# A change to a kernel

A Trainium2 kernel in raw Bass. Each change is traced through the code before it is run; then its result is given, and at the end why.

## The inputs

From the reference program:

~~~python
kernel_name = 'mk_xattn_ffn_d4_seqx_r8_99d41a'
~~~

The reference program's inputs, by name, type and shape:

~~~text
x: float32 [64, 64, 128]
ctx_1024: float32 [64, 64, 128]
mask_BxS2_bk0: bool [64, 64]
L0_xattn_Wq: float32 [128, 8]
L0_xattn_bq: float32 [8]
L0_xattn_Wout: float32 [128, 128]
L0_xattn_bout: float32 [128]
L0_ffn_Wr: float32 [128, 8]
L0_ffn_W1: float32 [8, 128, 512]
L0_ffn_W2: float32 [8, 512, 128]
L1_xattn_ifgate_w: float32 [16, 384]
L1_xattn_ifgate_b: float32 [16]
L1_xattn_outnorm_w: float32 [128]
L1_ffn_router_w: float32 [8, 128]
L1_ffn_router_b: float32 [8]
L1_ffn_lang_w: float32 [4, 128]
L1_ffn_lang_b: float32 [4]
L1_ffn_w1: float32 [8, 128, 512]
L1_ffn_b1: float32 [8, 512]
L1_ffn_w2: float32 [8, 512, 128]
L1_ffn_b2: float32 [8, 128]
L2_xattn_Wq: float32 [128, 128]
L2_xattn_bq: float32 [128]
L2_xattn_Wk: float32 [128, 128]
L2_xattn_bk: float32 [128]
L2_xattn_Wv: float32 [128, 128]
L2_xattn_bv: float32 [128]
L2_xattn_Wo: float32 [128, 128]
L2_xattn_bo: float32 [128]
L2_ffn_gate_w: float32 [16, 128]
L2_ffn_Wg: float32 [16, 512, 128]
L2_ffn_Wu: float32 [16, 512, 128]
L2_ffn_Wd: float32 [16, 128, 512]
L2_ffn_Sg: float32 [256, 128]
L2_ffn_Su: float32 [256, 128]
L2_ffn_Sd: float32 [128, 256]
L3_xattn_q_w: float32 [128, 128]
L3_xattn_q_b: float32 [128]
L3_xattn_kv_w: float32 [128, 256]
L3_xattn_kv_b: float32 [256]
L3_xattn_proj_w: float32 [128, 128]
L3_xattn_proj_b: float32 [128]
L3_ffn_rw1: float32 [128, 512]
L3_ffn_rb1: float32 [512]
L3_ffn_rw2: float32 [512, 8]
L3_ffn_rb2: float32 [8]
L3_ffn_W1: float32 [8, 128, 512]
L3_ffn_b1: float32 [8, 512]
L3_ffn_W2: float32 [8, 512, 128]
L3_ffn_b2: float32 [8, 128]
~~~

## The kernel

This version passes the check below. Parts that the changes do not touch are left out, as marked.

~~~python
from contextlib import ExitStack
import concourse.bass as bass
from concourse import mybir
STAGES = 8
ALU = mybir.AluOpType
ACT = mybir.ActivationFunctionType
F32 = mybir.dt.float32
I32 = mybir.dt.int32
U8 = mybir.dt.uint8
BF16 = mybir.dt.bfloat16
AX = mybir.AxisListType
P = 128
B, S, D = 64, 64, 128
T = B * S
NT = T // P
CH = 512
NC = T // CH
TPC = CH // P
FF = 512
HS = FF // P
LN_EPS = 1e-5
# ... lines 22 to 28 stand in the diff
class Kernel:
    def __init__(self, nc, ctx, dram):
        self.nc, self.ctx, self.dram, self.sems, self.old_sems = nc, ctx, dram, [], []
        self.x = self.sb("x", [P, NT, D])
        self.xn_rows = self.sb("xn", [P, NT, GROW])
        self.xn = self.xn_rows[:, :, 0:D]
        self.xnT = self.sb("xnT", [P, T])
        self.stats = self.sb("stats", [P, NT, 6])
        self.ctxT = self.sb("ctxT", [P, T])
        self.ident = self.sb("ident", [P, P])
        self.spare = self.sb("spare", [1, 1])
        self.ones = self.sb("ones", [P, P])
        self.psum = ctx.enter_context(nc.psum_tensor("psum", [P, 8 * CH], F32))
        self.bank = [self.psum[:, i * CH:(i + 1) * CH] for i in range(8)]
    def sb(self, name, shape, dt=F32):
        return self.ctx.enter_context(self.nc.sbuf_tensor(name, shape, dt))
    def sem(self, name):
        self.sems.append(self.nc.alloc_semaphore(name=name))
        return self.sems[-1]
    def end_stage(self):
        self.old_sems, self.sems = self.sems, []
# ... lines 50 to 52 left out
    def load_root_table(self):
        self.nc.scalar.activation(self.spare[:], self.zeros[0:1, 0:1], ACT.Sqrt)
    def scratch(self, name, shape):
        return self.nc.dram_tensor(name, shape, F32, kind="Internal").ap()
class Steps:
    def __init__(self, eng, sem):
        self.eng, self.sem, self.n = eng, sem, 0
# ... lines 60 to 63 left out
def flat(ap):
    return ap.rearrange("p a b -> p (a b)")
def tile_stats(k, j):
    return k.nc.vector.bn_stats(k.stats[:, j, :], k.x[:, j, :])
def load_inputs(k):
# ... lines 69 to 72 left out
    k.zeros = k.sb("zeros", [P, XROW])
    tables, attention_tables = make_tables(k), make_attention_tables(k)
    rows = k.dram["x"].rearrange("b s d -> (b s) d").rearrange("(j p) d -> p j d", p=P)
# ... lines 76 to 115 left out
class Weights:
# ... lines 117 to 120 left out
    def sb(self, name, shape, dt=F32):
        return self.st.enter_context(self.k.nc.sbuf_tensor(f"{self.tag}_{name}", shape, dt))
# ... lines 123 to 151 left out
class MlstmWeights(Weights):
# ... lines 153 to 155 left out
        self.w, self.bias = self.sb("w", [P, 2, 3, 32]), self.sb("bias", [P, 2])
# ... lines 157 to 161 left out
    def fetch(self, sp):
# ... lines 163 to 165 left out
        for q in range(2):
            sp.dma_start(self.w[:, q, :, 0:8], dram["ifgate_wT"].rearrange("(i d) g -> d i g", i=3)[:, :, q * 8:(q + 1) * 8]).then_inc(self.loaded, 16)
            rows = dram["L1_xattn_ifgate_b"][q * 8:(q + 1) * 8].rearrange("(d o) -> d o", o=1)
# ... lines 169 to 194 left out
        self.bias = self.sb("bias", [P, D])
        self.wv_turned, self.wvo, self.bv_rows = self.sb("wv_turned", [P, D]), self.sb("wvo", [P, D]), self.sb("bv_rows", [P, P])
        self.row_f, self.row = self.sb("row_f", [2, P]), self.sb("row", [2, P], BF16)
# ... lines 198 to 207 left out
class ContextOfMasked:
# ... lines 209 to 243 left out
    def project_value(self, pe, c):
# ... lines 245 to 247 left out
        for t in range(TPC):
            at = (c * TPC + t) * P
# ... lines 250 to 290 left out
class ChoiceWeights(Weights):
    TOTAL, NX, W, SS = 64, 16, 32, 2
# ... lines 293 to 356 left out
        zeros = self.k.zeros[:, 0:self.w.VB].rearrange("p (o c w) -> p o c w", o=1, w=self.w.VW)
# ... lines 358 to 395 left out
def layer_norm(k, n, w):
# ... lines 397 to 402 left out
    with ExitStack() as st:
# ... lines 404 to 409 left out
        with nc.Block() as block:
            @block.vector
            def _(dve):
                s = k.stats
                TT, TS, STT = nc.vector.tensor_tensor, nc.vector.tensor_scalar, nc.vector.scalar_tensor_tensor
# ... lines 415 to 434 left out
                def copy(g):
                    dve.wait_ge(turned, g + 1)
                    nc.vector.tensor_copy(k.xnT[:, g * CH:(g + 1) * CH], k.bank[g][:]).then_inc(copied["dve"], 1)
# ... lines 438 to 468 left out
            def _(act):
# ... lines 470 to 472 left out
                def copy(g):
                    act.wait_ge(turned, g + 1)
                    nc.scalar.copy(k.xnT[:, g * CH:(g + 1) * CH], k.bank[g][:]).then_inc(copied["act"], 1)
# ... lines 476 to 484 left out
def autocorrelation_attention(k, weights):
    nc = k.nc
    DH, TOP, W = 8, 11, 32
    ROW = T // 4
    HALF = ROW // 2
    BC = B // 4
    with ExitStack() as st:
        def sb(name, shape, dt=F32):
            return st.enter_context(nc.sbuf_tensor(f"a0_{name}", shape, dt))
        def sem(name):
            return k.sem(f"a0_{name}")
# ... lines 496 to 514 left out
        with nc.Block() as block:
# ... lines 516 to 537 left out
            def _(pe):
                pe.wait_ge(wl, weights.TOTAL)
                pe.wait_ge(k.ctx_loaded, 16)
                for i, src in enumerate((k.xnT, k.ctxT)):
                    for r in range(2):
                        for c in range(4):
                            at = c * ROW + r * HALF
# ... lines 545 to 548 left out
                for n in range(BC):
                    ns = slice(n * S, (n + 1) * S)
                    for c in range(4):
                        rows = slice(c * W, (c + 1) * W)
                        nc.tensor.matmul(k.bank[4 + c][0:S, 0:S], qk[rows, 1, ns], qk[rows, 0, ns], start=n == 0, stop=n == BC - 1)
                    for c in range(4):
                        rows = slice(c * W, (c + 1) * W)
# ... lines 556 to 597 left out
            def _(dve):
# ... lines 599 to 622 left out
                for g in range(NC):
                    dve.wait_ge(om, g + 1)
                    xs = flat(k.x[:, g * TPC:(g + 1) * TPC, :])
# ... lines 626 to 629 left out
def wait(eng, sem, value):
    if not isinstance(value, int) or value > 0:
        eng.wait_ge(sem, value)
# ... lines 633 to 636 left out
def make_tables(k):
# ... lines 638 to 648 left out
    def fill(pool):
# ... lines 650 to 669 left out
        while w < NT:
            pool.wait_ge(made, n)
            nc.gpsimd.tensor_scalar(k.tokval[:, w:2 * w], k.tokval[:, 0:w], float(2 ** w), None, ALU.mult).then_inc(made, 1)
            n, w = n + 1, 2 * w
    return fill
def bc(ap, shape, axis):
    names = list("abcd"[:len(ap.shape)])
    if axis == len(names):
        src = " ".join(names[:-1]) + f" ({names[-1]} o)"
    else:
        src = " ".join(names[:axis]) + f" (o {names[axis]}) " + " ".join(names[axis + 1:])
    out = names[:axis] + ["o"] + names[axis:]
    return ap.rearrange(f"{src} -> {' '.join(out)}", o=1).broadcast_to(shape)
class Moe:
    def __init__(self, k, tag, choices, w1, w2, act, b1=None, b1_rows=None, b2=None):
        self.k, self.tag, self.choices, self.act = k, tag, choices, act
        self.w1, self.w2, self.b1, self.b1_rows, self.b2 = w1, w2, b1, b1_rows, b2
        self.packed = choices * NT
        self.parts = self.packed + NE - 1
def route(k, st, m, weights, beside=None):
    nc, tag = k.nc, m.tag
    def sb(name, shape, dt=F32):
        return st.enter_context(nc.sbuf_tensor(f"{tag}_{name}", shape, dt))
    SH = (P, NT, NE)
    GR = 8
    N, W = m.parts, 32
    ROWS_OF = m.choices * NT
    SHIFT = 17 if m.choices == 2 else 18
    lg = m.lg
    m.cols = m.packed
# ... lines 700 to 706 stand in the diff
            return tmp.enter_context(nc.sbuf_tensor(f"{tag}_{name}", shape, dt))
        t1, t2, oh1, oh2, any_ = [tb(n, [P, NT, NE]) for n in ("t1", "t2", "oh1", "oh2", "any")]
        mx = tb("mx", [P, 4, NT])
        gate = tb("gate", [P, 2, NT])
        cnt, cum, exc, slotv = [tb(n, [P, NE, NT]) for n in ("cnt", "cum", "exc", "slotv")]
        small = tb("small", [P, 3, NE])
        smalli = tb("smalli", [P, 3, NE], I32)
        part_rows, part_cols = tb("part_rows", [P, 2, P]), tb("part_cols", [P, 2, P])
        begun, below = tb("begun", [P, 4, N]), tb("below", [P, N])
        tile_f, tile_no = tb("tile_f", [1, N]), tb("tile_no", [1, 2, N], I32)
        slot, sloti, sloti2 = tb("slot", [P, 2, NT]), tb("sloti", [P, 2, NT], I32), tb("sloti2", [P, 2, NT], I32)
# ... lines 718 to 723 left out
        ti, choice_i = [tb(n, [P, m.cols], I32) for n in ("ti", "choice_i")]
# ... lines 725 to 735 left out
        with nc.Block() as block:
# ... lines 737 to 743 left out
            def _(dve):
                step = Steps(dve, steps)
                TT, TS, RED = nc.vector.tensor_tensor, nc.vector.tensor_scalar, nc.vector.tensor_reduce
# ... lines 747 to 773 left out
                first, n_e, cut, off = exc[:, :, 0], small[:, 0], small[:, 1], small[:, 2]
                first_i, rest_i, tile_i = [smalli[:, i] for i in range(3)]
                def rows(block, lo=0):
# ... lines 777 to 788 left out
                STT = nc.vector.scalar_tensor_tensor
                TT(part_rows[:, 0].rearrange("p (b w) -> p b w", w=W)[:, :, 0:NE], bc(tile_i, (P, P // W, NE), 1),
                   bc(off, (P, P // W, NE), 1), ALU.add).then_inc(rows_made, 1)
                STT(out=rows(1, 1), in0=cut[:, 1:], scalar=float(P), in1=n_e[:, 0:NE - 1], op0=ALU.mult, op1=ALU.add).then_inc(rows_made, 1)
                STT(out=rows(2), in0=cut, scalar=float(P), in1=n_e, op0=ALU.mult, op1=ALU.add).then_inc(rows_made, 1)
                nc.vector.tensor_copy(rows(3), cut).then_inc(rows_made, 1)
                step(TT(slotv[:], k.bank[0][:, 0:NE * NT].rearrange("p (j e) -> p e j", e=NE), exc[:], ALU.add))
                for c, hot in enumerate((oh1, oh2)[:m.choices]):
                    step(TT(t1[:], hot[:], slotv[:].rearrange("p e j -> p j e"), ALU.mult))
                    step(RED(slot[:, c, :], t1[:], AX.X, ALU.add))
                n = m.choices
                step(nc.vector.tensor_copy(sloti[:, 0:n], slot[:, 0:n]))
# ... lines 801 to 806 left out
                late_step = Steps(dve, late)
                def begin_parts():
                    dve.wait_ge(rows_turned, 2)
                    late_step(nc.vector.tensor_copy(part_cols[:].rearrange("p a b -> p (a b)"), k.bank[7][:, 0:2 * P]))
                    TS(begun[:], k.part_no[:, :, 0:N], part_cols[:, 0, 0:1], None, ALU.is_ge).then_inc(parts_begun, 1)
                def finish_parts():
                    dve.wait_ge(parts_found, 1)
                    expert, upto, off_at, from_ = [k.bank[7][:, b * N:(b + 1) * N] for b in (0, 2, 3, 1)]
                    TT(m.mine[:], k.slot_at[:, 0:N], from_, ALU.is_ge).then_inc(late, 1)
                    TT(below[:], k.slot_at[:, 0:N], upto, ALU.is_lt).then_inc(late, 1)
                    TT(tile_f[:], k.iota_f[0:1, 0:N], off_at[0:1], ALU.subtract).then_inc(late, 1)
                    late_step.n += 3
                    dve.wait_ge(late, late_step.n)
                    TT(m.mine[:], m.mine[:], below[:], ALU.mult).then_inc(late, 1)
                    TS(tile_no[:, 0], tile_f[:], float(m.packed - 1), None, ALU.min).then_inc(late, 1)
# ... lines 822 to 829 stand in the diff
                    TT(picked[:, g % 2], col_of[:], bc(fii[:, js], (P, m.cols, GR), 1), ALU.is_equal).then_inc(tile_hot, 1)
                    TT(ohr[:, g % 2], row_of[:], bc(fri[:, js], (P, P, GR), 1), ALU.is_equal).then_inc(tile_hot, 1)
                    dve.wait_ge(tile_hot, 2 * g + 2)
                    TT(ohi[:, g % 2], picked[:, g % 2], bc(tokv[:, js], (P, m.cols, GR), 1), ALU.mult).then_inc(oh, 1)
                    if g == TURN:
                        begin_parts()
                    if g == FINISH:
                        finish_parts()
                if m.b1 is not None:
                    dve.wait_ge(b1_turned, 1)
                    late_step(nc.vector.tensor_copy(m.b1[:], k.bank[0][:, 0:NE * HS]))
                dve.wait_ge(one_used, NG)
                late_step(TS(ti[:], k.bank[1][:, 0:m.cols].bitcast(I32), SHIFT, None, ALU.arith_shift_right))
                TS(m.dst[:], ti[:], -float(CODE0 * ROWS_OF), None, ALU.add).then_inc(late, 1)
                late_step.n += 1
                if m.choices == 2:
                    late_step(TS(choice_i[:], ti[:], 1, None, ALU.bitwise_and))
                    TS(m.src[:], m.dst[:], 1, None, ALU.arith_shift_right)
                    TS(m.second[:], choice_i[:], 0.0, None, ALU.add)
            @block.gpsimd
            def _(pool):
# ... lines 851 to 855 left out
                nc.gpsimd.memset(part_rows[:, 1, 1:NE], float(FF)).then_inc(tables, 1)
                if beside is not None:
                    beside.pool(pool)
            @block.scalar
            def _(act):
# ... lines 861 to 866 left out
                if beside is not None:
                    beside.scalar_rest(act)
            @block.tensor
            def _(pe):
                if beside is not None:
                    beside.tensor_first(pe)
                pe.wait_ge(steps, count_any(m))
                nc.tensor.matmul(k.bank[0][:, 0:NE * NT], k.tri[:], flat(any_[:]), start=True, stop=True)
                nc.tensor.matmul(k.bank[0][:, NE * NT:], k.ones[:], flat(any_[:]), start=True, stop=True).then_inc(rk, 1)
                if beside is not None:
# ... lines 877 to 879 left out
                for i in range(2):
                    nc.tensor.transpose(k.bank[7][:, i * P:(i + 1) * P], part_rows[:, i, :], k.ident[:]).then_inc(rows_turned, 1)
                for g in range(NG):
                    pe.wait_ge(oh, g + 1)
                    for u in range(GR):
                        at = g * GR + u
                        last = nc.tensor.matmul(k.bank[1][:, 0:m.cols], ohr[:, g % 2, :, u], ohi[:, g % 2, :, u],
                                                start=at == 0, stop=at == NT * m.choices - 1)
                    last.then_inc(one_used, 1)
                    if g == TURN + 1:
                        pe.wait_ge(parts_begun, 1)
                        nc.tensor.matmul(k.bank[7][:, 0:4 * N], part_cols[:, 1, :], flat(begun[:]), start=True, stop=True).then_inc(parts_found, 1)
                    if g == NG - 2 and m.b1 is not None:
                        pe.wait_ge(wl, 16 * len(weights))
                        nc.tensor.transpose(k.bank[0][:, 0:NE * HS], m.b1_rows[:], k.ident[0:NE * HS, 0:NE * HS]).then_inc(b1_turned, 1)
def count_any(m):
    return 13
# ... lines 897 to 920 stand in the diff
        back = [k.sem(f"{tag}_y_back{q}") for q in range(PARTS)]
        second, whole, pool_added, stored = [k.sem(f"{tag}_{s}") for s in ("second_added", "first_added", "first_added_by_pool", "out_stored")]
        QUARTER = TP * m.choices * D
        results = [(m.w1, m.w2)[q // 2][:, q % 2 * QUARTER:(q % 2 + 1) * QUARTER].rearrange("p (j c d) -> p j c d", j=TP, c=m.choices)
# ... lines 925 to 937 stand in the diff
        def wait_whole(eng, q):
            eng.wait_ge((whole, pool_added)[q % 2], q // 2 + 1)
        with nc.Block() as block:
# ... lines 941 to 948 stand in the diff
                if out is not None:
                    for q in range(PARTS):
                        wait_whole(sp, q)
                        sp.dma_start(out[:, tiles(q), :], k.x[:, tiles(q), :]).then_inc(stored, 16)
                    sp.wait_ge(stored, 16 * PARTS)
            @block.gpsimd
# ... lines 955 to 973 stand in the diff
                        pool.wait_ge(second, q + 1)
                    add(nc.gpsimd, 0, q).then_inc(pool_added, 1)
# ... lines 976 to 1136 stand in the diff
                        tile_stats(k, q * TP + t)
                for q in range(PARTS):
                    if m.choices == 2:
                        add(nc.vector, 1, q).then_inc(second, 1)
                        dve.wait_ge(second, q + 1)
                    if q % 2 == 0:
                        add(nc.vector, 0, q).then_inc(whole, 1)
                    elif out is None and q == 1:
                        measure(0)
                if out is None:
                    for q in range(1, PARTS):
                        measure(q)
def token_logits(k, tag, lg, w, cols, loaded, total, bias=None):
    nc = k.nc
    W = 32
# ... lines 1152 to 1185 left out
def moe_top1(k, weights):
    nc = k.nc
    with ExitStack() as st:
        def sb(name, shape, dt=F32):
            return st.enter_context(nc.sbuf_tensor(name, shape, dt))
        w1, w2 = sb("f0_w1", [P, NE * FF]), sb("f0_w2", [P, NE * FF])
# ... lines 1192 to 1228 left out
def mlstm(k, weights):
    nc = k.nc
    NH, DH, CAP = 8, 16, 15.0
    G, W = NH // 2, 32
    HW = DH + 1
    VW = 2 * HW
    VB = G * VW
    ROW = T // 4
    HALF = ROW // 2
    with ExitStack() as st:
        def sb(name, shape, dt=F32):
            return st.enter_context(nc.sbuf_tensor(f"a1_{name}", shape, dt))
        def sem(name):
            return k.sem(f"a1_{name}")
        TT, TS, STT = nc.vector.tensor_tensor, nc.vector.tensor_scalar, nc.vector.scalar_tensor_tensor
        w, bias, gain, v2 = weights.w, weights.bias, weights.gain, weights.v2
# ... lines 1245 to 1247 left out
        rows4 = sb("rows", [P, 4, 2, HALF])
        pre_i, pre_f, lfc, top = [rows4[:, n] for n in range(4)]
        keep, cut = sb("keep", [P, HALF]), sb("cut", [P, HALF])
# ... lines 1251 to 1283 left out
        def within(m, n):
            return not isinstance(m, int) or m < n
# ... lines 1286 to 1291 left out
        def load_maxima(eng, p):
            for u in range(2):
                for b in range(2):
                    at = 4 * u + 2 * b + p
                    src = d_m.rearrange("(g p) (m u b t) -> p u b m g t", p=2, u=2, b=2, t=S)[p, u, b]
# ... lines 1297 to 1302 left out
        with nc.Block() as block:
# ... lines 1304 to 1318 left out
            def _(pool):
# ... lines 1320 to 1343 left out
                def body(m, u):
                    wait(pool, s_done, m - 1)
                    g.tensor_tensor(qs[u][:], k.xnT[:, bass.ds(m * P, P)], k.ones[:], ALU.mult)
                    g.tensor_tensor(km[u][:], bc(k.ctxT[:, bass.ds(m * P, P)].rearrange("d (b s) -> d b s", b=2), (P, 2, 2, S), 2),
                                    parity[:].rearrange("d (o h w) -> d o h w", o=1, w=1).broadcast_to((P, 2, 2, S)), ALU.mult).then_inc(km_ready, 1)
                    if reached(m, 3):
                        norm(m - 3, 1 - u)
# ... lines 1351 to 1353 left out
                for c in range(NT // 8):
                    js = slice(8 * c, 8 * c + 8)
                    pool.wait_ge(scaled, c + 1)
                    xs = flat(k.x[:, js, :])
                    g.tensor_tensor(xs, hg[:, js].rearrange("p j h d -> p (j h d)"), xs, ALU.add).then_inc(x_added, 1)
            @block.tensor
            def _(pe):
                pe.wait_ge(w_ready, 1)
                for q in (1, 0):
                    for i, src in enumerate((k.xnT, k.ctxT)):
                        for r in range(2):
                            for c in range(4):
                                at = c * ROW + r * HALF
# ... lines 1367 to 1385 left out
                def scores(m, u):
                    pe.wait_ge(km_ready, m + 1)
                    wait(pe, p_ready, m)
                    for b in range(2):
                        for g in range(G):
                            rows = slice(W * g, W * (g + 1))
# ... lines 1392 to 1404 left out
                def body(m, u):
                    if within(m, NT - 1):
                        scores(m + 1, 1 - u)
                    weigh(m, u)
                    if within(m, NT - 2):
                        decay(m + 2, u)
# ... lines 1411 to 1465 left out
                def body(m, u):
                    if within(m, NT - 1):
                        decay(m + 1, 1 - u)
                    evacuate(m, u)
# ... lines 1470 to 1521 left out
                def body(m, u):
                    if reached(m, 4):
                        square_sum(m - 4, u)
                    multiply(m, u)
                    if within(m, NT - 1):
                        shift(m + 1, 1 - u)
# ... lines 1528 to 1562 left out
        def sb(name, shape, dt=F32):
            return st.enter_context(nc.sbuf_tensor(f"f1_{name}", shape, dt))
        w1, w2 = sb("w1", [P, NE * FF]), sb("w2", [P, NE * FF])
        b1, b1_rows, b2 = sb("b1", [P, NE * HS]), sb("b1_rows", [NE * HS, P]), sb("b2", [P, NE * D])
# ... lines 1567 to 1607 left out
        def sb(name, shape, dt=F32):
            return st.enter_context(nc.sbuf_tensor(f"f3_{name}", shape, dt))
        w1, w2 = sb("w1", [P, NE * FF]), sb("w2", [P, NE * FF])
        b1, b1_rows, b2 = sb("b1", [P, NE * HS]), sb("b1_rows", [NE * HS, P]), sb("b2", [P, NE * D])
# ... lines 1612 to 1618 left out
        up, act_done, down, copied, turned = [k.sem("f3_router_" + s) for s in (
            "up_done", "relu_done", "second_done", "logits_copied", "logits_turned")]
# ... lines 1621 to 1677 left out
        def sb(name, shape, dt=F32):
            return st.enter_context(nc.sbuf_tensor(f"a2_{name}", shape, dt))
        def sem(name):
            return k.sem(f"a2_{name}")
# ... lines 1682 to 1686 left out
        dropped, zeroed, biased, q_done, q_out, s_done, maxed, shifted, expd, summed, inverted, turned, pT_ready, pv, added = [sem(n) for n in (
            "masks_made", "weights_zeroed", "x_biased", "q_done", "q_copied", "scores_done", "maximum_found", "scores_shifted", "exp_done",
            "sums_done", "sums_inverted", "weights_turned", "turned_copied", "pv_done", "x_added")]
# ... lines 1690 to 1823 left out
        def sb(name, shape, dt=F32):
            return st.enter_context(nc.sbuf_tensor(f"a3_{name}", shape, dt))
        def sem(name):
            return k.sem(f"a3_{name}")
# ... lines 1828 to 1831 left out
        row_f, row = sb("row_f", [2, P]), sb("row", [2, P], BF16)
        slot = sb("slot", [P, NS])
# ... lines 1834 to 1871 left out
                def body(m, u):
                    if isinstance(m, int):
                        pool.wait_ge(q_out, m // TPC + 1)
                    wait(pool, s_done, m - 1)
                    ts = bass.ds(m * P, P)
                    g.tensor_tensor(qr[u][:], qT[:, ts], k.ones[:], ALU.mult)
                    g.tensor_tensor(km[u][:], bc(kT[:, ts].rearrange("d (b s) -> d b s", b=2), (P, 2, NS, S), 2),
                                    slot[:].rearrange("d (o h w) -> d o h w", o=1, w=1).broadcast_to((P, 2, NS, S)), ALU.mult).then_inc(kq_ready, 1)
                    xs = flat(k.x[:])[:, bass.ds(m * D, D)]
                    g.tensor_tensor(xs, xs, pb[:], ALU.add).then_inc(x_biased, 1)
# ... lines 1882 to 1928 left out
                def body(m, u):
                    if not is_last(m):
                        scores(m + 1, 1 - u)
                    if not early(m, 2):
                        turn_heads(m - 2, u)
                    if not early(m, 1):
                        weigh(m - 1, 1 - u)
                    if not early(m, 2):
                        project_out(m - 2, u)
                    turn(m, u)
# ... lines 1939 to 1970 left out
                def body(m, u):
                    if not early(m, 2):
                        copy_heads(m - 2, u)
                    copy_turned(m, u)
                    if not is_last(m):
                        exp(m + 1, 1 - u)
# ... lines 1977 to 2017 left out
                def body(m, u):
                    if not is_last(m):
                        shift(m + 1, 1 - u)
                    if not early(m, 2):
                        add(m - 2)
                    if not early(m, 1):
                        divide(m - 1, 1 - u)
                    if not early(m, 2):
                        measure(m - 2)
# ... lines 2027 to 2046 left out
        def sb(name, shape, dt=F32):
            return st.enter_context(nc.sbuf_tensor(f"f2_{name}", shape, dt))
        def sem(name):
            return k.sem(f"f2_{name}")
        TT, TS, RED, CP = nc.vector.tensor_tensor, nc.vector.tensor_scalar, nc.vector.tensor_reduce, nc.vector.tensor_copy
# ... lines 2052 to 2076 left out
        slots = sb("slots", [P, HI, EG])
        bits = sb("bits", [P, EG, CT], I32)
        token = sb("token", [P, NX, CT], I32)
        xs = sb("xs", [P, 2, CT, XROW])
        kept = sb("kept", [P, 2, CT])
        xsT = sb("xsT", [P, 2, CAP])
# ... lines 2083 to 2093 left out
        gathered = [[sem(f"gathered{u}{t}") for t in range(CT)] for u in range(2)]
        scattered, loaded = sem("scattered"), [sem(f"w_loaded{u}") for u in range(2)]
        turned, xsT_ready, up, gelu, mul, down, y_ready, scores_kept = [sem(s) for s in (
            "x_turned", "x_copied", "up_done", "gelu_done", "multiplied", "down_done", "y_ready", "scores_kept")]
# ... lines 2098 to 2174 left out
                def gather(e):
                    if e % EG == 0:
                        pool.wait_ge(tokens_ready, e // EG + 1)
                    for t in range(CT):
                        nc.gpsimd.indirect_dma_start(xs[:, e % 2, t, :], None, k.d_xs,
                                                     bass.IndirectOffsetOnAxis(token[:, e, t:t + 1], 0)).then_inc(gathered[e % 2][t], 16)
# ... lines 2181 to 2288 left out
                def body(i, group=0, end=False):
                    for u in range(2):
                        e = 2 * i + u
                        ahead = (i + u, 1 - u)
                        more = not (end and u)
                        for s in range(1, HS - 1):
                            up_slice(i, u, s)
                        if more:
                            turn(*ahead)
                        up_slice(i, u, HS - 1)
                        if more:
                            up_slice(*ahead, 0)
                        if group and u == 0:
                            rank(group)
                        if group and u:
                            invert(group, 1)
                        pe.wait_ge(mul, HS * e + HS)
                        wait(pe, y_ready, e)
                        for t in range(CT):
                            for s in range(HS):
                                last = nc.tensor.matmul(k.bank[6][:, t * P:(t + 1) * P], h[:, s, t * P:(t + 1) * P], wd[:, u, s, :],
                                                        start=s == 0, stop=s == HS - 1)
                        last.then_inc(down, 1)
                        if group and u == 0:
                            invert(group, 0)
                    if group:
                        invert(group, 2)
                        invert(group, 3)
                        place(group)
# ... lines 2318 to 2350 left out
                def copy(i, u):
                    e = 2 * i + u
                    act.wait_ge(turned, e + 1)
                    wait(act, up, HS * (e - 1))
                    nc.scalar.copy(xsT[:, u, :], k.bank[0][:]).then_inc(xsT_ready, 1)
                def body(i, end=False):
                    for u in range(2):
                        e = 2 * i + u
                        for s in range(HS):
                            if s == HS - 1 and not (end and u):
                                copy(i + u, 1 - u)
                            act.wait_ge(up, HS * e + s + 1)
                            wait(act, mul, HS * e + s - 1)
                            nc.scalar.activation(g[:, s % 2, :], k.bank[1 + s % 2][:], ACT.Gelu).then_inc(gelu, 1)
# ... lines 2365 to 2562 left out
~~~

## The check

Each version is built for the chip and then run in the instruction-level simulator with its race detector on. The run must end, and the outputs must be finite and agree with the reference within bounds. A version can fail by a data race, a semaphore race, a deadlock, NaN or inf, wrong values, a read of memory that it has not written, or a refusal by the build. The simulator fills memory that was never written with NaN and refuses most reads of bytes that still belong to an earlier tile.

## Change 1, to the kernel above

~~~diff
--- before.py
+++ after.py
@@ -22,7 +22,7 @@
 BIG = 3.0e38
 NE = 8
 YROWS = 2 * T
-SEG_RING = 16
+SEG_RING = 32
 CODE0 = 63
 XROW = 144
 GROW = D + 2
@@ -700,7 +700,7 @@
     m.second = sb("second", [P, m.cols])
     m.dst = sb("dst", [P, m.cols], I32)
     m.src = sb("src", [P, m.cols], I32) if m.choices == 2 else m.dst
-    m.expert, m.code = sb("expert", [1, N], I32), sb("code", [1, N], I32)
+    m.expert, m.code, m.pair = [sb(name, [1, N], I32) for name in ("expert", "code", "pair")]
     m.mine = sb("mine", [P, N])
     with ExitStack() as tmp:
         def tb(name, shape, dt=F32):
@@ -822,8 +822,10 @@
                     late_step.n += 2
                     dve.wait_ge(late, late_step.n)
                     late_step(TS(tile_no[:, 1], tile_no[:, 0], SEG_RING - 1, None, ALU.bitwise_and))
-                    TT(m.code[:], expert[0:1], tile_no[:, 1], ALU.add)
                     nc.vector.tensor_copy(m.expert[:], expert[0:1])
+                    late_step(TT(m.code[:], expert[0:1], tile_no[:, 1], ALU.add))
+                    STT(out=m.pair[:, 0:N - 2], in0=expert[0:1, 2:N], scalar=float(SEG_RING), in1=m.code[:, 0:N - 2], op0=ALU.mult, op1=ALU.add)
+                    nc.vector.tensor_copy(m.pair[:, N - 2:], m.code[:, N - 2:])
                 for g in range(NG):
                     js = slice(g * GR, (g + 1) * GR)
                     wait(dve, one_used, g - 1)
@@ -897,24 +899,26 @@
 def experts(k, m, out=None, beside=None):
     nc, tag = k.nc, m.tag
     M, N = m.packed, m.parts
-    RX, RY, RT = 28, SEG_RING, 4
+    RX, RY, RT, RP = TPC, SEG_RING, 4, 16
     LATE = NE - 1
+    LOOPED = M // TPC - 2
+    CLEARED = 16 * RY // TPC
     BH, BY = (k.bank[4], k.bank[5]), (k.bank[6], k.bank[7])
     with ExitStack() as st:
         def sb(name, shape, dt=F32):
             return st.enter_context(nc.sbuf_tensor(f"{tag}_{name}", shape, dt))
         xs = sb("xs", [P, RX, GROW])
-        slot_gate, part_gate = sb("slot_gate", [P, RY]), sb("part_gate", [P, RT])
+        slot_gate, part_gate, gate_tmp = sb("slot_gate", [P, RY]), sb("part_gate", [P, RT]), sb("gate_tmp", [P, TPC])
         xsT = sb("xsT", [P, RT, P])
         w1e = sb("w1e", [P, RT, FF])
         hpre = sb("hpre", [P, 2, HS, P]) if m.b1 is not None else None
         hT = sb("hT", [P, RT, HS, P])
         y = sb("y", [P, RY, D])
         y_sum = sb("y_sum", [P, RT, D]) if m.b2 is not None else None
-        gathered = [k.sem(f"{tag}_gathered{u}") for u in range(RX)]
-        scattered = [k.sem(f"{tag}_scattered{u}") for u in range(RY)]
-        x_turned, x_copied, w_copied, up, biased, activated, down, y_ready, gate_kept, y_summed, y_cleared, part_gated, first_turned = [k.sem(f"{tag}_{s}") for s in (
-            "x_turned", "x_copied", "w_copied", "up_done", "biased", "activated", "down_done", "y_ready", "gate_kept", "y_summed",
+        gathered = [k.sem(f"{tag}_gathered{u}") for u in range(TPC)]
+        scattered = [k.sem(f"{tag}_scattered{u}") for u in range(TPC)]
+        x_turned, x_copied, w_copied, up, biased, activated, down, y_ready, gates_kept, gates_scaled, y_summed, y_cleared, part_gated, first_turned = [k.sem(f"{tag}_{s}") for s in (
+            "x_turned", "x_copied", "w_copied", "up_done", "biased", "activated", "down_done", "y_ready", "gates_kept", "gates_scaled", "y_summed",
             "y_cleared", "part_gated", "first_turned")]
         up_read = activated if m.b1 is None else biased
         PARTS, TP = 4, NT // 4
@@ -925,13 +929,18 @@
                    for q in range(PARTS)]
         def tiles(q):
             return slice(q * TP, (q + 1) * TP)
-        def code_of(eng, n):
-            code = eng.value_load(m.code[0:1, n:n + 1], min_val=0, max_val=(NE - 1) * FF + RY - 1)
-            return eng.snap(code & ((NE - 1) * FF)), eng.snap(code & (RY - 1))
         def last_part(t):
             return min(t + LATE, N - 1)
-        def landed(eng, sems, t):
-            eng.wait_ge(sems[t % len(sems)], 16 * (t // len(sems) + 1))
+        def row_landed(eng, g, u):
+            eng.wait_ge(gathered[u], 16 * (g + 1))
+        def fours(eng, body):
+            body(0)
+            with eng.Fori(1, LOOPED) as i:
+                body(i)
+            for i in range(LOOPED, (N + TPC - 1) // TPC):
+                body(i)
+        def within(n, limit):
+            return not isinstance(n, int) or n < limit
         def add(eng, c, q):
             eng.wait_ge(back[q], 16)
             return eng.tensor_tensor(k.x[:, tiles(q), :], results[q][:, :, c, :], k.x[:, tiles(q), :], ALU.add)
@@ -941,8 +950,8 @@
             @block.sync
             def _(sp):
                 sp.wait_ge(w_copied, N)
-                for u in range(RY):
-                    sp.wait_ge(scattered[u], 16 * len(range(u, M, RY)))
+                for u in range(TPC):
+                    sp.wait_ge(scattered[u], CLEARED + 16 * len(range(u, M, TPC)))
                 rows = k.d_y[0:m.choices * T, :].rearrange("(p j c) d -> p j c d", j=NT, c=m.choices)
                 for q in range(PARTS):
                     sp.dma_start(results[q], rows[:, tiles(q)]).then_inc(back[q], 16)
@@ -955,19 +964,21 @@
             def _(pool):
                 def gather(t):
                     nc.gpsimd.indirect_dma_start(xs[:, t % RX, :], None, k.d_xn,
-                                                 bass.IndirectOffsetOnAxis(m.src[:, t:t + 1], 0)).then_inc(gathered[t % RX], 16)
+                                                 bass.IndirectOffsetOnAxis(m.src[:, t:t + 1], 0)).then_inc(gathered[t % TPC], 16)
                 def scatter(t):
+                    pool.wait_ge(scattered[t % TPC], CLEARED + 16 * (t // TPC))
                     nc.gpsimd.indirect_dma_start(k.d_y, bass.IndirectOffsetOnAxis(m.dst[:, t:t + 1], 0),
-                                                 y[:, t % RY, :], None).then_inc(scattered[t % RY], 16)
-                for t in range(RX):
-                    gather(t)
-                for t in range(M):
-                    if t + RX < M:
-                        pool.wait_ge(x_turned, t + 1)
-                        pool.wait_ge(gate_kept, t + 1)
-                        gather(t + RX)
-                    pool.wait_ge(y_ready, last_part(t) + 1)
-                    scatter(t)
+                                                 y[:, t % RY, :], None).then_inc(scattered[t % TPC], 16)
+                BEHIND = 3
+                for g in range(M // TPC + BEHIND):
+                    for t in range(g * TPC, min((g + 1) * TPC, M)):
+                        if g:
+                            pool.wait_ge(x_turned, t - TPC + 1)
+                            pool.wait_ge(gates_kept, g)
+                        gather(t)
+                    for t in range(max((g - BEHIND) * TPC, 0), (g - BEHIND + 1) * TPC):
+                        pool.wait_ge(y_ready, last_part(t) + 1)
+                        scatter(t)
                 nc.gpsimd.drain()
                 for q in range(1, PARTS, 2):
                     if m.choices == 2:
@@ -976,161 +987,176 @@
             @block.tensor
             def _(pe):
                 def expert_of(n):
-                    return pe.value_load(m.expert[0:1, n:n + 1], min_val=0, max_val=(NE - 1) * FF)
+                    return pe.value_load(m.expert[0:1, bass.ds(n, 1)], min_val=0, max_val=(NE - 1) * FF)
                 def turn_x(g):
-                    if g >= RY // TPC:
-                        pe.wait_ge(x_copied, last_part(g * TPC + TPC - 1 - RY) + 1)
-                    for t in range(g * TPC, (g + 1) * TPC):
-                        landed(pe, gathered, t)
-                        nc.tensor.transpose(k.psum[:, t % RY * P:(t % RY + 1) * P], xs[:, t % RX, 0:D], k.ident[:]).then_inc(x_turned, 1)
-                def up_proj(n):
-                    u = n % RT
+                    if not isinstance(g, int) or g >= RP // TPC:
+                        pe.wait_ge(x_copied, g * TPC + TPC - RP + LATE)
+                    for u in range(TPC):
+                        row_landed(pe, g, u)
+                        nc.tensor.transpose(k.psum[:, bass.ds(((g & 3) * TPC + u) * P, P)], xs[:, u, 0:D], k.ident[:]).then_inc(x_turned, 1)
+                def turn_first(n):
+                    for t in range(n + 1):
+                        row_landed(pe, 0, t)
+                        nc.tensor.transpose(BY[n][:, t * P:(t + 1) * P], xs[:, t, 0:D], k.ident[:]).then_inc(first_turned, 1)
+                def up_proj(n, u):
                     pe.wait_ge(w_copied, n + 1)
                     pe.wait_ge(x_copied, n + 1)
                     wait(pe, up_read, n - 1)
                     for s in range(HS):
-                        last = nc.tensor.matmul(BH[n % 2][:, s * P:(s + 1) * P], w1e[:, u, s * P:(s + 1) * P],
-                                                xsT[:, u, :], start=True, stop=True)
+                        last = nc.tensor.matmul(BH[u % 2][:, s * P:(s + 1) * P], w1e[:, u % RT, s * P:(s + 1) * P],
+                                                xsT[:, u % RT, :], start=True, stop=True)
                     last.then_inc(up, 1)
-                def down_proj(n, e):
+                def down_proj(n, u, e):
                     pe.wait_ge(activated, n + 1)
                     wait(pe, y_ready, n - 1)
                     for s in range(HS):
-                        last = nc.tensor.matmul(BY[n % 2][:, 0:D], hT[:, n % RT, s, :], m.w2[:, bass.ds(e + s * D, D)],
+                        last = nc.tensor.matmul(BY[u % 2][:, 0:D], hT[:, u, s, :], m.w2[:, bass.ds(e + s * D, D)],
                                                 start=s == 0, stop=s == HS - 1)
                     last.then_inc(down, 1)
-                def turn_first(n):
-                    for t in range(n + 1):
-                        landed(pe, gathered, t)
-                        nc.tensor.transpose(BY[n][:, t * P:(t + 1) * P], xs[:, t, 0:D], k.ident[:]).then_inc(first_turned, 1)
+                def body(i):
+                    for u in range(TPC):
+                        n = TPC * i + u
+                        if within(n, N):
+                            e = expert_of(n)
+                            if within(n + 2, N):
+                                up_proj(n + 2, u + 2)
+                            if u == 1 and isinstance(i, int) and i == 0:
+                                turn_x(1)
+                            if u == 3 and within(i + 2, M // TPC):
+                                turn_x(i + 2)
+                            down_proj(n, u, e)
                 if beside is not None:
                     beside.tensor_last(pe)
                 turn_first(0)
-                up_proj(0)
+                up_proj(0, 0)
                 turn_first(1)
                 if beside is not None:
                     pe.wait_ge(beside.v_out, NC)
                 turn_x(0)
-                up_proj(1)
-                for n in range(N):
-                    e = expert_of(n)
-                    if n + 2 < N:
-                        up_proj(n + 2)
-                    if n % TPC == 1 and n - 1 + TPC < M:
-                        turn_x(n // TPC + 1)
-                    down_proj(n, e)
+                up_proj(1, 1)
+                fours(pe, body)
             @block.scalar
             def _(act):
-                codes, slots = {}, {}
                 def read_code(n):
-                    codes[n], slots[n] = code_of(act, n)
-                def copy_x(n):
-                    slot = slots.pop(n)
-                    act.wait_ge(x_turned, min(n // TPC * TPC + TPC, M))
+                    code = act.value_load(m.code[0:1, bass.ds(n, 1)], min_val=0, max_val=(NE - 1) * FF + RY - 1)
+                    return act.snap(code & ((NE - 1) * FF)), act.snap(code & (RP - 1))
+                def copy_x(n, u, slot):
+                    act.wait_ge(x_turned, min(n // TPC * TPC + TPC, M) if isinstance(n, int) else n - u % TPC + TPC)
                     wait(act, up, n - RT + 1)
-                    nc.scalar.copy(xsT[:, n % RT, :], k.psum[:, bass.ds(slot * P, P)]).then_inc(x_copied, 1)
-                def copy_first(n):
-                    slot = slots.pop(n)
+                    nc.scalar.copy(xsT[:, u % RT, :], k.psum[:, bass.ds(slot * P, P)]).then_inc(x_copied, 1)
+                def copy_first(n, slot):
                     act.wait_ge(first_turned, (1, 3)[n])
                     src = BY[0][:, 0:P] if n == 0 else BY[1][:, bass.ds(act.snap(slot & 1) * P, P)]
                     nc.scalar.copy(xsT[:, n, :], src).then_inc(x_copied, 1)
-                def copy_w(n):
-                    nc.scalar.copy(w1e[:, n % RT, :], m.w1[:, bass.ds(codes.pop(n), FF)]).then_inc(w_copied, 1)
-                def activate(n):
+                def copy_w(u, e):
+                    nc.scalar.copy(w1e[:, u % RT, :], m.w1[:, bass.ds(e, FF)]).then_inc(w_copied, 1)
+                def activate(n, u):
                     wait(act, down, n - RT + 1)
                     if m.b1 is None:
                         act.wait_ge(up, n + 1)
-                        src = BH[n % 2][:]
+                        src = BH[u % 2][:]
                     else:
                         act.wait_ge(biased, n + 1)
-                        src = hpre[:, n % 2].rearrange("p s t -> p (s t)")
-                    nc.scalar.activation(hT[:, n % RT].rearrange("p s t -> p (s t)"), src, m.act).then_inc(activated, 1)
+                        src = hpre[:, u % 2].rearrange("p s t -> p (s t)")
+                    nc.scalar.activation(hT[:, u % RT].rearrange("p s t -> p (s t)"), src, m.act).then_inc(activated, 1)
+                def body(i):
+                    for u in range(TPC):
+                        n = TPC * i + u
+                        if within(n + 3, N):
+                            e, slot = read_code(n + 3)
+                            copy_x(n + 3, u + 3, slot)
+                            copy_w(u + 3, e)
+                        if within(n + 2, N):
+                            activate(n + 2, u + 2)
                 nc.scalar.activation(k.spare[:], k.zeros[0:1, 0:1], m.act)
-                for n in range(2):
-                    read_code(n)
-                    copy_w(n)
+                e0, slot0 = read_code(0)
+                copy_w(0, e0)
+                e1, slot1 = read_code(1)
+                copy_w(1, e1)
                 if beside is not None:
                     beside.scalar_last(act)
-                copy_first(0)
-                copy_first(1)
-                read_code(2)
-                copy_w(2)
-                activate(0)
-                copy_x(2)
-                read_code(3)
-                copy_w(3)
-                activate(1)
-                for n in range(N):
-                    if n + 3 < N:
-                        copy_x(n + 3)
-                    if n + 2 < N:
-                        activate(n + 2)
-                    if n + 4 < N:
-                        read_code(n + 4)
-                        copy_w(n + 4)
+                copy_first(0, slot0)
+                copy_first(1, slot1)
+                e2, slot2 = read_code(2)
+                copy_w(2, e2)
+                activate(0, 0)
+                copy_x(2, 2, slot2)
+                activate(1, 1)
+                fours(act, body)
                 if out is None:
                     k.load_root_table()
             @block.vector
             def _(dve):
-                codes = {}
-                def bias(n):
+                def read_codes(n):
+                    pair = dve.value_load(m.pair[0:1, bass.ds(n, 1)], min_val=0, max_val=(NE - 1) * FF * (RY + 1) + RY - 1)
+                    return dve.snap((pair >> 12) & ((NE - 1) * HS)), dve.snap((pair >> 2) & ((NE - 1) * D)), dve.snap(pair & (RY - 1))
+                def bias(n, u, column):
                     dve.wait_ge(up, n + 1)
                     wait(dve, activated, n - 1)
-                    nc.vector.tensor_tensor(hpre[:, n % 2], BH[n % 2][:].rearrange("p (s t) -> p s t", s=HS),
-                                            bc(m.b1[:, bass.ds(codes[n][0] >> 7, HS)], (P, HS, P), 2), ALU.add).then_inc(biased, 1)
-                def keep_gate(t):
-                    landed(dve, gathered, t)
-                    wait(dve, part_gated, last_part(t - RY) + 1 if t >= RY else 0)
-                    row, at = xs[:, t % RX], slot_gate[:, t % RY:t % RY + 1]
+                    nc.vector.tensor_tensor(hpre[:, u % 2], BH[u % 2][:].rearrange("p (s t) -> p s t", s=HS),
+                                            bc(m.b1[:, bass.ds(column, HS)], (P, HS, P), 2), ALU.add).then_inc(biased, 1)
+                def keep_gates(g):
+                    for u in range(TPC):
+                        row_landed(dve, g, u)
+                    wait(dve, part_gated, TPC * g - TPC)
+                    rows = xs[:]
+                    at = slot_gate[:, bass.ds((g & (RY // TPC - 1)) * TPC, TPC)]
                     if m.choices == 1:
-                        nc.vector.tensor_scalar(at, row[:, D:D + 1], 1.0, None, ALU.mult).then_inc(gate_kept, 1)
+                        nc.vector.tensor_scalar(at, rows[:, :, D], 1.0, None, ALU.mult).then_inc(gates_kept, 1)
                     else:
-                        nc.vector.scalar_tensor_tensor(out=at, in0=row[:, D + 1:D + 2], scalar=m.second[:, t:t + 1],
-                                                       in1=row[:, D:D + 1], op0=ALU.mult, op1=ALU.add).then_inc(gate_kept, 1)
-                def gate_part(n):
-                    dve.wait_ge(gate_kept, min(n, M - 1) + 1)
+                        wait(dve, gates_kept, g)
+                        nc.vector.tensor_tensor(gate_tmp[:], rows[:, :, D + 1], m.second[:, bass.ds(TPC * g, TPC)], ALU.mult).then_inc(gates_scaled, 1)
+                        dve.wait_ge(gates_scaled, g + 1)
+                        nc.vector.tensor_tensor(at, gate_tmp[:], rows[:, :, D], ALU.add).then_inc(gates_kept, 1)
+                def clear_y(g):
+                    if not isinstance(g, int) or g:
+                        for u in range(TPC):
+                            dve.wait_ge(scattered[u], 16 * (g + 1))
+                    nc.vector.memset(flat(y[:])[:, bass.ds((g & (RY // TPC - 1)) * TPC * D, TPC * D)], 0.0).then_inc(y_cleared, 1)
+                def gate_part(n, u, group, slot):
+                    dve.wait_ge(gates_kept, group + 1)
                     wait(dve, y_ready, n - RT + 1)
-                    nc.vector.tensor_tensor(part_gate[:, n % RT:n % RT + 1], slot_gate[:, bass.ds(codes[n][1], 1)], m.mine[:, n:n + 1],
+                    nc.vector.tensor_tensor(part_gate[:, u:u + 1], slot_gate[:, bass.ds(slot, 1)], m.mine[:, bass.ds(n, 1)],
                                             ALU.mult).then_inc(part_gated, 1)
-                def clear_y(t):
-                    if t >= RY:
-                        landed(dve, scattered, t - RY)
-                    nc.vector.memset(y[:, t % RY, :], 0.0).then_inc(y_cleared, 1)
-                def add_part(n):
-                    e, slot = codes.pop(n)
+                def add_part(n, u, group, column, slot):
                     dve.wait_ge(down, n + 1)
-                    src = BY[n % 2][:, 0:D]
+                    src = BY[u % 2][:, 0:D]
                     if m.b2 is not None:
                         wait(dve, y_ready, n - RT + 1)
-                        nc.vector.tensor_tensor(y_sum[:, n % RT, :], src, m.b2[:, bass.ds(e >> 2, D)], ALU.add).then_inc(y_summed, 1)
+                        nc.vector.tensor_tensor(y_sum[:, u, :], src, m.b2[:, bass.ds(column, D)], ALU.add).then_inc(y_summed, 1)
                         dve.wait_ge(y_summed, n + 1)
-                        src = y_sum[:, n % RT, :]
+                        src = y_sum[:, u, :]
                     dve.wait_ge(part_gated, n + 1)
-                    dve.wait_ge(y_cleared, min(n, M - 1) + 1)
+                    dve.wait_ge(y_cleared, group + 1)
                     wait(dve, y_ready, n)
                     rows = y[:, bass.ds(slot, 1), :].rearrange("p o d -> p (o d)")
-                    nc.vector.scalar_tensor_tensor(out=rows, in0=src, scalar=part_gate[:, n % RT:n % RT + 1], in1=rows,
+                    nc.vector.scalar_tensor_tensor(out=rows, in0=src, scalar=part_gate[:, u:u + 1], in1=rows,
                                                    op0=ALU.mult, op1=ALU.add).then_inc(y_ready, 1)
-                for t in range(RY):
-                    clear_y(t)
-                for n in range(3):
-                    codes[n] = code_of(dve, n)
-                for n in range(2):
-                    keep_gate(n)
-                    if m.b1 is not None:
-                        bias(n)
-                keep_gate(2)
-                for n in range(N):
-                    if n + 2 < N and m.b1 is not None:
-                        bias(n + 2)
-                    if n + 3 < N:
-                        codes[n + 3] = code_of(dve, n + 3)
-                    if n + 3 < M:
-                        keep_gate(n + 3)
-                    if RY <= n < M:
-                        clear_y(n)
-                    gate_part(n)
-                    add_part(n)
+                def body(i):
+                    group = min(i, M // TPC - 1) if isinstance(i, int) else i
+                    for u in range(TPC):
+                        n = TPC * i + u
+                        if within(n, N):
+                            column, from_, slot = read_codes(n)
+                            if within(n + 2, N) and m.b1 is not None:
+                                bias(n + 2, u + 2, column)
+                            gate_part(n, u, group, slot)
+                            add_part(n, u, group, from_, slot)
+                            if u == 1 and isinstance(i, int) and i == 0:
+                                keep_gates(1)
+                            if u == 3 and within(i + 2, M // TPC):
+                                keep_gates(i + 2)
+                            if u == 2 and within(i + 1, M // TPC):
+                                clear_y(i + 1)
+                for u in range(TPC):
+                    nc.vector.memset(slot_gate[:, u:u + 1], 0.0).then_inc(scattered[u], CLEARED)
+                clear_y(0)
+                if m.b1 is not None:
+                    for n in range(2):
+                        e = dve.value_load(m.expert[0:1, n:n + 1], min_val=0, max_val=(NE - 1) * FF)
+                        bias(n, n, dve.snap(e >> 7))
+                keep_gates(0)
+                fours(dve, body)
                 def measure(q):
                     wait_whole(dve, q)
                     for t in range(TP):
~~~

### Trace

1. Hunks in order.
 - `SEG_RING` goes from 16 to 32.
 - `m.pair`, int32 `[1, N]`, is added beside `m.expert` and `m.code`.
 - `finish_parts` now waits after `m.code` and writes `m.pair`.
 - `experts`: `RX` goes from 28 to 4 and `RP = 16`; `LOOPED`, `CLEARED` and `gate_tmp` are new. `gathered` and `scattered` shrink to four semaphores each, and `gates_kept` and `gates_scaled` replace `gate_kept`.
 - `fours` and `row_landed` replace `code_of` and `landed`.
 - SP's waits include `CLEARED`.
 - Pool: gathers go in fours, scatters run three groups behind, and each scatter waits on its own semaphore.
 - PE, ACT and DVE: bodies of four parts under `Fori`.

2. Constants. With two choices M = 64 and N = 71, so `LOOPED` = 14 and the static tail is i = 14 to 17. With one choice M = 32 and N = 39, so `LOOPED` = 6 and the tail is 6 to 9. `CLEARED` = 16·32/4 = 128. `xs` loses 24·130·4 = 12480 bytes per partition and `y` gains 16·512 = 8192, so `experts` shrinks. `route` grows by about 284 bytes or less for `m.pair`.

3. Does `m.pair` decode? It holds expert[n+2]·32 + expert[n] + (tile & 31), with experts being multiples of 512. Next expert e2 sits at bit 14, the current one e at bits 9 to 11, the tile at bits 0 to 4. `(pair >> 12) & 28` gives 4·e2, the `b1` column; `(pair >> 2) & 896` gives 128·e, the `b2` column; `pair & 31` gives the slot. The maximum is 3584·33 + 31 = 118303, below 2^24, so the fp32 arithmetic is exact. The STT has one PSUM input (`expert`) and one SBUF input, within the Trainium skill's rule of at most one PSUM tensor input on VectorE. It reads `m.code` after `late_step(TT(m.code...` has waited. The last two entries come from `m.code`; their column is unused because `within(n + 2, N)` is false. All bytes are written in `route`'s block, ahead of `experts`.

4. Gathers. Group g into `xs[:, u]` waits `x_turned` ≥ t − 3 and `gates_kept` ≥ g. For t = 4: x_turned 1 and gates_kept 1, so both readers of row 0 are done. `turn_first` reads rows 0 and 1 too, but earlier on PE, whose matmuls the Trainium skill says complete in program order. PE and DVE wait `16 * (g + 1)`; the next gather on that semaphore cannot issue until both have passed, so partial DMA counts never mix.

5. Does the scatter count line up? `clear_y(g)` needs tile 4(g−8)+u landed: 128 + 16·(g−7) = 16(g+1), exactly the wait. For g = 1 to 7 the wait is 32 to 128, met by DVE's `then_inc(scattered[u], CLEARED)`. For g = 8 it is 144, the first scatter complete. Each scatter waits `CLEARED + 16 * (t // TPC)`, so one DMA is in flight per semaphore. SP waits 128 + 256 = 384 at M = 64. The Trainium skill advises a DMA semaphore that is zero at first DMA use; here it starts at 128. Every scatter and later wait is offset by that amount, and the first scatter waits for it, so the increments and waits remain ordered.

6. PSUM ring. `turn_x(g)` uses bank g & 3. Its wait is 4g + 4 − 16 + 7 = 4g − 5; the old one was also 4g − 5. Does the register form, which waits at g = 3 where the old code did not, hang? It is called at n = 7 after `up_proj(9)`, which already waited x_copied 10, so 7 is met. On ACT the code is masked with `RP - 1`, so slot = tile & 15. A pending copy of part ≥ 4i+6 reads tile ≥ 4i−1, group i−1 or later, never the bank of group i+2 until that group is turned; `copy_x` waits for the whole group (`n - u % TPC + TPC`).

7. ACT order. `copy_x(n+3)` waits up ≥ n, then `copy_w(n+3)` overwrites the same `w1e` slot, so the wait covers both. `u + 3` modulo 4 matches (n+3) % 4. `activate(n+2)` waits down n−1. Trip i = 0: copy_x(3) needs x_turned 4 from `turn_x(0)`; copy_x(4) needs 8 from `turn_x(1)` at PE n = 1, preceded only by `up_proj(3)`, which needs part 3's copies. It moves.

8. Does Pool's delayed scatter close a cycle? Gather group g+1 comes after scatter group g−3, which needs y_ready 4(g−3)+3+8 = 4g−1. `turn_x(g+1)` is at PE n = 4g−1, before `down_proj(4g-1)`, with 4g−1 down projections already issued. So add_part(4g−2) can finish. For g = 3: y_ready 11, turn_x(4) at n = 11, down_proj(10) already issued. DVE at 4g−2 needs bias(4g), whose up_proj(4g) is at PE n = 4g−2. There is no slack to spare, but no cycle. On DVE, `keep_gates(i+2)` comes after add_part(4i+3); its gather needs y_ready 4i+3, already reached, and its own wait needs part_gated 4i+4, just incremented.

9. End trips. `turn_x` and `keep_gates` reach group 15 at i = 13 and stop; `clear_y(15)` comes at i = 14; for i > 15 `group` is 15. The last part is 70 at i = 17, u = 2. With one choice, `turn_x` ends at group 7 at i = 5 and the last part is 38.

10. Small rings on DVE. `gate_tmp` is rewritten only after `gates_kept` ≥ g, and read after `gates_scaled`. `part_gate` and `y_sum` at u = n % 4 wait y_ready n−3. `slot_gate` group g overwrites group g−8, whose last part is 4g−22, covered by part_gated 4g−4. `y` is cleared before use through `y_cleared` ≥ group+1.

11. Residual suspicion: the memsets of `slot_gate[:, u:u + 1]` and `keep_gates(0)` write the same four columns. With two choices the `gates_scaled` wait stands between. With one choice only gather waits stand between, but both are VectorE writes on one in-order queue with nothing reading the zeros. The Trainium skill calls that queue strict FIFO and warns of stale reads after writes; no such read exists here.

12. Forecast: no certain fault is found. The riskiest new access is the reuse of `y` and the shared `scattered` counts, closed by `dve.wait_ge(scattered[u], 16 * (g + 1))` together with the per-scatter wait. The remaining doubt is the semaphore preload and the memset overlap. A pass is expected.

Verdict before the run: it passes the check (chance of passing: 75 in 100).

### Result

The version failed with a data race.

~~~text
RaceCondition: Single-core race (core 0)
WRITE(f0_slot_gate) without proper synchronization with prior op WRITE(f0_slot_gate) which is DVE instruction #228, but this WRITE is only synchronized with DVE instructions through #227.
Prior Instruction I-3300 : DVE Memset out=[dt.float32@f0_slot_gate_set:[[32, 128], [1, 1]]] mode=Const constant=0  update:S[f0_scattered0]+=128
Current Instruction I-3309 : DVE TensorScalarPtr wait:S[f0_gathered3]>=16 out=[dt.float32@f0_slot_gate_set:[[32, 128], [1, 4]]] in=[dt.float32@f0_xs_set+128:[[520, 128], [130, 4]], 1] op0=AluOpType.mult reverse0=False op1=AluOpType.bypass reverse1=False apply_transpose=False is_tensor_scalar_addr=False is_scalar_tensor_tensor=False is_tensor_tensor_scan=False negate_second_output=False  update:S[f0_gates_kept]++1
~~~

## Trying a fix

Step 11 names the overlapping writes but wrongly lets queue order excuse them. In `f0`, I-3300, DVE #228, is the `u = 0` memset of `slot_gate`, which adds 128 to `f0_scattered0`. I-3309 is the one-choice write of `keep_gates(0)` to columns 0 to 3. Its last wait is `f0_gathered3` >= 16, and the four gather waits prove nothing about the memsets, so DVE completion is known only through #227. An older zero could land over a gate. The added line `nc.vector.memset(slot_gate[:, u:u + 1], 0.0)` sets this off. All four columns share the fault, so this repair waits for all four memsets before the first gate write. Their own counts, `scattered[u]` at `CLEARED`, already signal it. With two choices the `gates_scaled` wait already stands between.

~~~diff
--- before.py
+++ after.py
@@ -1156,4 +1156,6 @@
                         e = dve.value_load(m.expert[0:1, n:n + 1], min_val=0, max_val=(NE - 1) * FF)
                         bias(n, n, dve.snap(e >> 7))
+                for u in range(TPC):
+                    dve.wait_ge(scattered[u], CLEARED)
                 keep_gates(0)
                 fours(dve, body)
~~~

Each wait sees the 128 added by its column's memset, so all four writes are complete before `keep_gates(0)`. No deadlock arises, because the memsets precede the waits on DVE. The first scatter's increment comes after Pool's own wait for `CLEARED`, hence after the counted increment, so no semaphore race is added. No space changes. The main risk is a later fault in the looped bodies that this early stop hid; recounting their rings found none. Chance of passing: 84 in 100.

The patched version stopped with an error in the simulator.

~~~text
RuntimeError: Attempt to update semaphore #124 f0_scattered0 in software dma but it must start at 0 and instead its value is 128
~~~

### A second try, on top of the first

The reported `slot_gate` race is gone; a fault that it hid now shows. Semaphore #124, `f0_scattered0`, holds 128 when the first software DMA tries to update it. The 128 is `CLEARED`, added by the `slot_gate` memset; the Trainium skill's DMA page asks for zero at first use. Step 5 raised this and dismissed it. All four `scattered` semaphores share it. The offset exists because a looped `clear_y(g)` needs a positive count before any scatter is due. This repair puts that offset on a semaphore no DMA updates. `y_freed` starts at 7 from DVE. Pool adds 1 after issuing each group from 1 on, when its scatter waits have proved the group before landed. `clear_y(g)` waits for g: 7 plus g - 7 landed groups.

~~~diff
--- before.py
+++ after.py
@@ -903,5 +903,5 @@
     LATE = NE - 1
     LOOPED = M // TPC - 2
-    CLEARED = 16 * RY // TPC
+    CLEARED = RY // TPC - 1
     BH, BY = (k.bank[4], k.bank[5]), (k.bank[6], k.bank[7])
     with ExitStack() as st:
@@ -918,4 +918,5 @@
         gathered = [k.sem(f"{tag}_gathered{u}") for u in range(TPC)]
         scattered = [k.sem(f"{tag}_scattered{u}") for u in range(TPC)]
+        y_freed, freed = k.sem(f"{tag}_y_freed"), sb("freed", [P, M // TPC])
         x_turned, x_copied, w_copied, up, biased, activated, down, y_ready, gates_kept, gates_scaled, y_summed, y_cleared, part_gated, first_turned = [k.sem(f"{tag}_{s}") for s in (
             "x_turned", "x_copied", "w_copied", "up_done", "biased", "activated", "down_done", "y_ready", "gates_kept", "gates_scaled", "y_summed",
@@ -952,5 +953,5 @@
                 sp.wait_ge(w_copied, N)
                 for u in range(TPC):
-                    sp.wait_ge(scattered[u], CLEARED + 16 * len(range(u, M, TPC)))
+                    sp.wait_ge(scattered[u], 16 * len(range(u, M, TPC)))
                 rows = k.d_y[0:m.choices * T, :].rearrange("(p j c) d -> p j c d", j=NT, c=m.choices)
                 for q in range(PARTS):
@@ -967,5 +968,5 @@
                                                  bass.IndirectOffsetOnAxis(m.src[:, t:t + 1], 0)).then_inc(gathered[t % TPC], 16)
                 def scatter(t):
-                    pool.wait_ge(scattered[t % TPC], CLEARED + 16 * (t // TPC))
+                    wait(pool, scattered[t % TPC], 16 * (t // TPC))
                     nc.gpsimd.indirect_dma_start(k.d_y, bass.IndirectOffsetOnAxis(m.dst[:, t:t + 1], 0),
                                                  y[:, t % RY, :], None).then_inc(scattered[t % TPC], 16)
@@ -980,4 +981,8 @@
                         pool.wait_ge(y_ready, last_part(t) + 1)
                         scatter(t)
+                    done = g - BEHIND
+                    if done > 0:
+                        pool.wait_ge(y_freed, CLEARED + done - 1)
+                        nc.gpsimd.memset(freed[:, done:done + 1], 0.0).then_inc(y_freed, 1)
                 nc.gpsimd.drain()
                 for q in range(1, PARTS, 2):
@@ -1110,7 +1115,5 @@
                         nc.vector.tensor_tensor(at, gate_tmp[:], rows[:, :, D], ALU.add).then_inc(gates_kept, 1)
                 def clear_y(g):
-                    if not isinstance(g, int) or g:
-                        for u in range(TPC):
-                            dve.wait_ge(scattered[u], 16 * (g + 1))
+                    wait(dve, y_freed, g)
                     nc.vector.memset(flat(y[:])[:, bass.ds((g & (RY // TPC - 1)) * TPC * D, TPC * D)], 0.0).then_inc(y_cleared, 1)
                 def gate_part(n, u, group, slot):
@@ -1149,6 +1152,5 @@
                             if u == 2 and within(i + 1, M // TPC):
                                 clear_y(i + 1)
-                for u in range(TPC):
-                    nc.vector.memset(slot_gate[:, u:u + 1], 0.0).then_inc(scattered[u], CLEARED)
+                nc.vector.memset(freed[:, 0:1], 0.0).then_inc(y_freed, CLEARED)
                 clear_y(0)
                 if m.b1 is not None:
@@ -1156,6 +1158,4 @@
                         e = dve.value_load(m.expert[0:1, n:n + 1], min_val=0, max_val=(NE - 1) * FF)
                         bias(n, n, dve.snap(e >> 7))
-                for u in range(TPC):
-                    dve.wait_ge(scattered[u], CLEARED)
                 keep_gates(0)
                 fours(dve, body)
~~~

Every `scattered` semaphore now starts at zero, and `slot_gate` loses the memsets that raced. `clear_y(8)` waits for 8, which Pool reaches after group 1's scatters at `y_ready` 15, far before DVE clears group 8, so no cycle appears. Pool's own wait orders its increments, and distinct `freed` columns avoid overlapping writes. `freed` takes at most 64 bytes per partition, within what `xs` gave back. Looped code that has not yet run remains the main doubt. Chance of passing: 80 in 100.

The patched version passed the check.

The patch cures both faults: the memsets that raced on `slot_gate` are gone, and only DMAs update `scattered`. The run confirms this in the simulator; the patched version was not run on a chip. The loops and groups of four stay. `clear_y` gives up its direct wait on `scattered`: a group's landing is signalled only after the next group's scatters are issued. Pool's self-wait on `y_freed` was not tested alone.

## Why change 1 failed

Two VectorE writes to the same bytes need a wait that proves the first complete, or an explicit drain, between them; queue order is not enough for the race detector. A semaphore that a software DMA updates must be 0 at the first such update, as the second run states. Before the change `keep_gate` was the only writer of `slot_gate`, and its reuse waited on `part_gated`. Only scatters incremented `scattered`.

On a chip, harm is unlikely: three memsets at most and `clear_y`'s memset come between. The Trainium skill's VectorE page says one intervening DVE op removes the stale read it measured; it measures no write-after-write.

The trace in hindsight. Step 11 found the exact pair, then closed it wrongly: "both are VectorE writes on one in-order queue with nothing reading the zeros". A write pair needs no reader to count as a race. The printed code showed the gap: the memsets increment only `scattered`, and no wait on `scattered` precedes `keep_gates(0)` on DVE.

Step 5 counted the preload correctly and even quoted the advice that a DMA semaphore be zero at first DMA use. It then argued that consistent offsets were enough. The second run refused the starting value itself, whatever the waits allowed for. The first try kept that preload and so met this second fault.

The recounts in steps 3, 6, 8 and 10 hold. Step 12 listed both the preload and the overlap as remaining doubt and still forecast a pass.

To carry over. When a VectorE or Pool instruction is added only to carry a semaphore increment, check the bytes it writes: the next write to them needs a wait that proves the first complete, even from the same engine's own queue, where an explicit drain serves too. Check the semaphore too: one that a software DMA updates must be 0 at the first such update, so its offset belongs on a semaphore that only compute engines increment.
